# A change to a kernel

A Trainium2 kernel in raw Bass. Each change is traced through the code before it is run; then its result is given, and at the end why.

## The inputs

From the reference program:

~~~python
kernel_name = 'mk_gnn_preln_d4_gnn_r32_783b6a'
~~~

The reference program's inputs, by name, type and shape:

~~~text
x: float32 [3125, 160]
src: int32 [100000]
dst: int32 [100000]
edge_attr_10: float32 [100000, 10]
edge_attr_3: float32 [100000, 3]
edge_attr_4: float32 [100000, 4]
edge_attr_64: float32 [100000, 64]
edge_attr_8: float32 [100000, 8]
node_vec1: float32 [3125, 1]
L0_gnn_W_skip0: float32 [64, 96]
L0_gnn_W_skip1: float32 [32, 32]
L0_gnn_W_nl0: float32 [64, 64]
L0_gnn_W_nl1: float32 [32, 32]
L0_gnn_W_fc1: float32 [64, 64]
L0_gnn_W_fc2: float32 [64, 224]
L0_gnn_W_out_s: float32 [96, 96]
L0_gnn_W_out_v: float32 [128, 32]
L1_gnn_W_si0: float32 [64, 64]
L1_gnn_W_si1: float32 [32, 32]
L1_gnn_W_l1_0: float32 [64, 64]
L1_gnn_W_l1_1: float32 [32, 32]
L1_gnn_W_l2_00: float32 [64, 64]
L1_gnn_W_l2_10: float32 [32, 64]
L1_gnn_W_l2_01: float32 [64, 32]
L1_gnn_W_l2_11: float32 [32, 32]
L1_gnn_W_fc1: float32 [10, 100]
L1_gnn_W_fc2: float32 [100, 192]
L2_gnn_W1: float32 [64, 64]
L2_gnn_W2: float32 [32, 64]
L2_gnn_W3: float32 [64, 32]
L2_gnn_W4: float32 [32, 32]
L2_gnn_W5: float32 [32, 32]
L2_gnn_Ws: float32 [64, 64]
L2_gnn_Wv: float32 [32, 32]
L3_gnn_W_sc_s: float32 [64, 64]
L3_gnn_W_sc_v: float32 [32, 32]
L3_gnn_W1_s: float32 [64, 64]
L3_gnn_W1_v: float32 [32, 32]
L3_gnn_W2_s: float32 [96, 64]
L3_gnn_W2_v: float32 [96, 32]
L3_gnn_W3: float32 [96, 1]
L3_gnn_fcW1: float32 [8, 64]
L3_gnn_fcW2: float32 [64, 192]
~~~

## The kernel

This version passes the check below. Parts that the changes do not touch are left out, as marked.

~~~python
import math
from contextlib import ExitStack
import concourse.bass as bass
from concourse import mybir
F32 = mybir.dt.float32
I32 = mybir.dt.int32
I16 = mybir.dt.int16
BF16 = mybir.dt.bfloat16
ALU = mybir.AluOpType
ACT = mybir.ActivationFunctionType
AX_X = mybir.AxisListType.X
DVE, POOL, SP, ACTIVATION = mybir.EngineType.DVE, mybir.EngineType.Pool, mybir.EngineType.SP, mybir.EngineType.Activation
TENSOR = mybir.EngineType.PE
P = 128
NODES, EDGES = 3125, 100000
S0, V1 = 64, 32
NF = S0 + 3 * V1
BLOCKS = -(-NODES // P)
NPAD = BLOCKS * P
BIN = 32
BINS = NPAD // BIN
PAD_NODE = -(-NODES // BIN) * BIN
COLS = -(-EDGES // P)
GT = 8
FULL_BINS = PAD_NODE // BIN
MAX_TILES = (EDGES + FULL_BINS * (P - 1)) // P + 1
HALF = GT // 2
GROUPS = -(-MAX_TILES // GT)
TILES = GROUPS * GT
SLOTS = TILES * P
# ... lines 31 to 36 stand in the diff
RING = 2
PRODS = 4
A_EF, A_SH, A_IDX, A_KEY, A_W = 0, 64, 67, 68, 69
B_10, B_8, B_4, B_IDX, B_KEY, B_W = 0, 10, 18, 22, 23, 32
N_SCALED = 12 + 3
EPS = 1e-5
STORES = 5
assert BLOCKS % STORES == 0
ENDS = (0, 6, 12, 18, 22, BLOCKS)
# ... lines 46 to 57 stand in the diff
assert WORK >= 2 * PRODS * 416 + 2 * 512
PREP_FROM = SEGMENTS[2]
VEC_CUTS = (0, SEGMENTS[1] * CHUNK, COLS)
PAD_STEP = NODES // (P * GT)
COMPACT = (1, 2, 3)
RING_COLS = 2 * GT
RECORD = 4
LAG_FL = LAG_SC + 1
RECORDS = (GROUPS + 1) * PAIRS
TILE_MASK, COLUMN_MASK = 1023, 1023
assert TILES <= TILE_MASK and COLS <= COLUMN_MASK
# ... lines 69 to 71 left out
assert IN_FLIGHT < LANES and GT % LANES == 0 and HALF % LANES == 0
# ... lines 73 to 78 left out
        self.sem, self.base = sem, base
def wait(eng, signal, value):
    if is_static(value) and value <= 0:
        return
    if isinstance(signal, Signal):
        eng.wait_ge(signal.sem, value + signal.base)
    else:
        eng.wait_ge(signal, value)
def pipeline(eng, n, first, last, extra, body):
    for s in range(first):
        body(s, s // 2, s % 2)
    assert (n - first - last) % 2 == 0
    with eng.Fori(0, (n - first - last) // 2) as i:
        for u in range(first, first + 2):
            body(i * 2 + u, i + u // 2, u % 2)
    for s in range(n - last, n + extra):
        body(s, s // 2, s % 2)
def pairs(eng, a, b, body):
    assert a % 2 == 0 and b % 2 == 0
    with eng.Fori(0, (b - a) // 2) as i:
        for u in range(2):
            body(i * 2 + (a + u), i + a // 2, u)
# ... lines 101 to 176 left out
        return self.normed.get(step - lag, [])
def gnn_program(nc, t):
    ctx = ExitStack()
    with ctx:
        def sb(name, shape, dt=F32):
            return ctx.enter_context(nc.sbuf_tensor(name, shape, dt))
        def sem(name):
            return ctx.enter_context(nc.semaphore(name))
        rows_dram = [nc.dram_tensor("rows_a", (SLOTS, A_W), F32).ap(),
                     nc.dram_tensor("rows_b", (TCOLS * P * P, B_W), F32).ap()]
        given_dram = nc.dram_tensor("rows_given", (P * COLS + P, B_W), F32).ap()
        sorted_dram = nc.dram_tensor("rows_sorted", (P * COLS + P, B_W), F32).ap()
        guide_dram = nc.dram_tensor("tile_guide", (1, RECORDS * RECORD), I32).ap()
        release_dram = nc.dram_tensor("release", (1, 2 * HALVES), I32).ap()
        index_dram = nc.dram_tensor("columns", (P, COLS), I32).ap()
        first_node_dram = nc.dram_tensor("tile_first_node", (TCOLS * P,), F32).ap()
        table_dram = [nc.dram_tensor(f"table_{n}", (NPAD, NF), F32).ap() for n in range(4)]
        x = sb("x", [P, BLOCKS * NF])
        attr = sb("attr", [P, BLOCKS])
        side = sb("side", [P, BLOCKS * 192])
        acc = sb("acc", [P, BINS * 256])
        ident = sb("ident", [P, P])
        iota_bin = sb("iota_bin", [P, BIN])
        iota_bins = sb("iota_bins", [P, BINS])
        tile_bins = sb("tile_bins_row", [1, LEAD + TCOLS * P], I32)
        w1 = {0: sb("w1_0", [P, P]), 1: sb("w1_1", [P, 4, 100]), 3: sb("w1_3", [P, 2, P])}
        w2 = {0: sb("w2_0", [P, 2, 224]), 1: sb("w2_1", [P, 192]), 3: sb("w2_3", [P, 2, 192])}
        wsum = {0: sb("wsum_0", [P, 2, 4, LAYERS[0].out])}
# ... lines 205 to 208 left out
        first_node = acc[:, BINS * LAYERS[1].width:BINS * LAYERS[1].width + TCOLS * P]
        fold_at = BINS * LAYERS[1].width + TCOLS * P
        turned_w = acc[:, fold_at:fold_at + 8 * 192].rearrange("p (i c r) -> p i c r", i=8, c=2)
        onehot_at = fold_at + 8 * 192
        assert tail >= onehot_at + 2 * GT * BIN
        onehot = [acc[:, onehot_at + GT * BIN * q:onehot_at + GT * BIN * (q + 1)].rearrange("p (t b) -> p t b", t=GT) for q in range(2)]
        guide_at = onehot_at + 2 * GT * BIN
        assert guide_at % (2 * GT) == 0
        guide = acc[0:1, guide_at:guide_at + RECORDS * RECORD].bitcast(I32)
        index_at = guide_at + RECORDS * RECORD
        index_cols = -(-COLS // RING_COLS) * RING_COLS
        index = acc[:, index_at:index_at + index_cols].bitcast(I32)
        assert tail >= index_at + index_cols and LEAD + TCOLS * P >= 2 * HALVES
# ... lines 222 to 228 left out
        gath_flat = gath_all[:, :, :].rearrange("p t c -> p (t c)")
# ... lines 230 to 244 left out
        index_r = [small[:, 10 + q, 0:RING_COLS].bitcast(I32) for q in range(2)]
        flat_keys, flat_index, turned_index = (side[:, TCOLS * P * i:TCOLS * P * (i + 1)] for i in range(3))
# ... lines 247 to 255 left out
            return weight_banks(n, u)[h], 224 * h if n == 1 else 0
        used = [0]
        def carve(words):
            a = used[0]
            used[0] += words
            assert used[0] <= BINS * 256
            return acc[:, a:a + words]
        even = COLS + COLS % 2
        stage = [[carve(CHUNK * w) for _ in range(2)] for w in (A_W, B_W)]
        pos_r = [carve(CHUNK).bitcast(I32) for _ in range(2)]
        blank = [carve(GT * w) for w in (A_W, B_W)]
# ... lines 267 to 272 stand in the diff
        key_next = carve(COLS).bitcast(I32)
        key_f = carve(COLS)
        int_a, int_b = carve(COLS).bitcast(I32), carve(COLS).bitcast(I32)
        bin_h = [carve(even // 2).bitcast(BF16)[:, 0:COLS] for _ in range(2)]
        sh = carve(3 * COLS)
        sh2 = carve(3 * COLS)
        norm = carve(COLS)
        pos_f = carve(COLS)
        tri, ones = carve(P), carve(P)
        tri_h = carve(P // 2).bitcast(BF16)
        one_at = carve(BINS).bitcast(BF16)[:, 0:2 * BINS - 1]
        ntile, first_tile, bins_f, pad, total_row = (carve(BINS) for _ in range(5))
        zero, total, tiles_of, first_slot = (carve(1) for _ in range(4))
        total_i = carve(1).bitcast(I32)
        base = [carve(COLS) for _ in range(2)]
        marks = [work[:, i * (even // 2):(i + 1) * (even // 2)].bitcast(BF16)[:, 0:COLS] for i in range(MARKS)]
        prefix = work[:, MARKS * (even // 2):MARKS * (even // 2) + COLS]
        assert MARKS * (even // 2) + COLS <= WORK
        by_tile = carve(TCOLS * BINS)
        falls = carve(1)
        tile_id, tile_bin, tile_pad, passed = (carve(TCOLS) for _ in range(4))
        tab = carve(TCOLS * 4).rearrange("p (c k) -> p c k", k=4)
        span, edge_i, some = carve(3), carve(3).bitcast(I32), carve(1)
        steps_of, advance = carve(2), carve(1)
        fours = carve(HALVES)
        rows_f, rows_i = carve(TCOLS * P), carve(TCOLS * P).bitcast(I32)
        release_row = carve(2 * HALVES).bitcast(I32)
        reached = [prefix[:, i * (HALVES // 2):(i + 1) * (HALVES // 2)].bitcast(BF16) for i in range(TCOLS)]
        assert HALVES % 2 == 0 and TCOLS * HALVES // 2 <= COLS
# ... lines 302 to 334 left out
        s_turned = sem("s_turned")
        s_index = sem("s_index")
        s_indexd = sem("s_indexd")
        s_pos = [sem(f"s_pos{o}") for o in range(2)]
        s_falls = sem("s_falls")
        s_flag_sum = sem("s_flag_sum")
        s_flag = sem("s_flag")
        s_starts = sem("s_starts")
        s_nodes_of = sem("s_nodes_of")
        s_stage = [[sem(f"s_stage{o}{q}") for q in range(2)] for o in range(2)]
        s_fill = [sem(f"s_fill{o}") for o in range(2)]
# ... lines 346 to 352 stand in the diff
        def signals(names, n):
            return {k: Signal(sem(f"s_{k}_{n}"), 0) for k in names.split()}
        s_p = [signals("stat var root rstd h side ht hts m tab td0 td1", 0)] + [signals("", n) for n in (1, 2, 3)]
        s_e = [signals("rows0 rows1" + (" zero" if n else "") + (" tr tc m1 hid w prod" if n != 2 else ""), n) for n in range(4)]
        s_c = [signals({0: "t1 sig t2"}.get(n, ""), n) for n in range(4)]
        in_lane = [16 * len(range(j, COLS, LANES)) for j in range(LANES)]
        by_column = [s_e[n] for n in COMPACT]
        for names, where, each in (("bn mean h side", s_p[1:], BLOCKS), ("ht hts m tab", (s_p[1], s_p[3]), BLOCKS),
                                   ("oh", s_e, GROUPS), ("sel", s_e, 2 * GROUPS), ("key", s_e[1:], GROUPS), ("td", s_p[1:], 16 * STORES),
                                   ("gt0 gt1 gt2 gt3", s_e[0:1], 0), ("arrived_tiles", s_e[0:1], 0),
                                   ("gc0", by_column, in_lane[0]), ("gc1", by_column, in_lane[1]), ("gc2", by_column, in_lane[2]),
# ... lines 364 to 370 left out
        s_p[1]["guess"] = Signal(sem("s_guess"), 0)
        s_newton = sem("s_newton")
        for k, first in (("root", 2), ("rstd", 1)):
            shared = sem(f"s_{k}")
            for n in range(first, 4):
                s_p[n][k] = Signal(shared, sum(len(steps[i].batches) for i in range(first - 1, n - 1)))
# ... lines 377 to 386 left out
        for half in range(2):
# ... lines 388 to 416 left out
        def rows_a(q):
            flat = rows[q][:, :, :].rearrange("p t c -> p (t c)")
            return flat[:, 0:GT * 64], flat[:, GT * 64:GT * A_W].rearrange("p (t c) -> p t c", t=GT)
        def rows_b(q):
            return rows[q][:, :, :].rearrange("p t c -> p (t c)")[:, 0:GT * B_W]
        def scratch(i):
            return small[:, i, :]
        RSTD, NMR = 0, 1
        def xj(j, n=1):
            return x[:, bass.ds(j * NF, n * NF)]
        def sj(j):
# ... lines 428 to 442 stand in the diff
                skip_runtime_bounds_check_because="bins and columns of tiles")
            bins = [nc.s_assert_within(v, 0, BINS - 1, skip_runtime_bounds_check_because="bins") for v in record[0:2]]
            return bins + list(record[2:4])
        def ring_column(column):
            return gath_flat[:, bass.ds((column & (RING_COLS - 1)) * NF, NF)]
        block = ctx.enter_context(nc.Block())
        @block.sync
        def _(sp):
            sp.dma_start(key_i[0], t["skey"]).then_inc(s_src, 16)
            sp.dma_start(sh, t["edge_attr_3"]).then_inc(s_vec, 16)
            sp.dma_start(key_i[1], t["dkey"][0:P * COLS].rearrange("(p c) -> p c", p=P)).then_inc(s_dst, 16)
            sp.dma_start(key_next, t["dkey"][1:P * COLS + 1].rearrange("(p c) -> p c", p=P)).then_inc(s_dst, 16)
            def stage_rows(c, half, q):
                wait(sp, s_scat[q], half * (16 * CHUNK))
                sp.sem_inc(s_apart["sp"], 1)
                sp.dma_start(stage[0][q], t["rows_a"][:, bass.ds(c * (CHUNK * A_W), CHUNK * A_W)]).then_inc(s_stage[0][q], 16)
            def given(c, half, q):
                if within(c, CHUNKS):
                    wait(sp, s_given[q], half * 16)
                    sp.sem_inc(s_apart["sp"], 1)
                    sp.dma_start(stage[1][q], t["rows_b"][:, bass.ds(c * (CHUNK * B_W), CHUNK * B_W)]).then_inc(s_stage[1][q], 16)
                if within(c - 1, CHUNKS):
                    wait(sp, s_fill[1], c * 2)
                    sp.sem_inc(s_apart["sp"], 1)
                    sp.dma_start(given_dram[0:P * COLS, :].rearrange("(p c) w -> p (c w)", p=P)[:, bass.ds((c - 1) * (CHUNK * B_W), CHUNK * B_W)],
                                 stage[1][1 - q]).then_inc(s_given[1 - q], 16)
            for c in range(2):
                stage_rows(c, 0, c)
# ... lines 471 to 475 left out
            sp.dma_start(flat_keys[:, 0:whole].bitcast(I32).rearrange("p (b e) -> p b e", e=P),
                         skeys[0:whole, :].rearrange("(b p) e -> p b e", p=P)).then_inc(s_skeys, 16)
            sp.dma_start(flat_keys[0:COLS - whole, whole:whole + P].bitcast(I32), skeys[whole:COLS, :]).then_inc(s_skeys, 16)
            sp.wait_ge(s_init, 16)
            step = 0
            for c in range(2, SEGMENTS[1]):
                for _ in range(GIVEN_FIRST + 1 if c == 2 else GIVEN_EACH):
                    given(step, step // 2, step % 2)
                    step += 1
                stage_rows(c, c // 2, c % 2)
            for step in range(step, CHUNKS + 1):
                given(step, step // 2, step % 2)
            def tables(n, parts):
                S, m = s_p[n], BLOCKS // STORES
                for i in parts:
                    wait(sp, S["h"] if n == 2 else S["tab"], m * (i + 1))
                    sp.dma_start(table_dram[n].rearrange("(j p) c -> p j c", p=P)[:, m * i:m * (i + 1), :],
                                 table[:, m * i * NF:m * (i + 1) * NF].rearrange("p (j c) -> p j c", j=m)).then_inc(S["td"].sem, 16)
            def edge_rows(n):
                S, L = s_e[n], LAYERS[n]
                o, w = (0, A_W) if L.rowsA else (1, B_W)
                if n == 0:
                    for q in range(2):
                        sp.wait_ge(s_scat[q], 16 * CHUNK * (CHUNKS // 2))
                src = rows_dram[o].rearrange("(g p t) c -> p g (t c)", p=P, t=GT)
                def body(g, half, q):
                    if not L.compact:
                        wait(sp, S["arrived_tiles"], g * 2 - 2)
                        sp.sem_inc(s_apart["sp"], 1)
                    wait(sp, S["sel"], g * 2 - 2)
                    sp.sem_inc(s_apart["sp"], 1)
                    if L.mlp:
                        wait(sp, S["tr"], g - 1)
                    sp.sem_inc(s_apart["sp"], 1)
                    if L.rowsA:
                        one = src[:, bass.ds(g, 1), :].rearrange("p g (t c) -> p (g t) c", t=GT)
# ... lines 512 to 514 left out
                    else:
                        sp.dma_start(rows_b(q).unsqueeze(1), src[:, bass.ds(g, 1), :]).then_inc(S[f"rows{q}"].sem, 16)
# ... lines 517 to 527 left out
                pairs(sp, 2, GROUPS, body)
            sp.wait_ge(s_out_rows, 2)
            records = guide_dram.rearrange("a (i r) -> a i r", r=RECORD)
            pairs_of = rows_i.rearrange("p (i h) -> p i h", h=2)
            with nc.allow_non_contiguous_dma(reason="a record per pair of tiles"):
                sp.dma_start(records[:, 0:LAG_FL, 0:2], pairs_of[2:3, 0:LAG_FL, :]).then_inc(s_written, 16)
                sp.dma_start(records[:, LAG_FL:, 0:2], pairs_of[2:3, 0:RECORDS - LAG_FL, :]).then_inc(s_written, 16)
                sp.dma_start(records[:, :, 2:4], pairs_of[3:4, 0:RECORDS, :]).then_inc(s_written, 16)
            sp.dma_start(first_node_dram.rearrange("(a c) -> a c", a=1), rows_f[1:2, :]).then_inc(s_written, 16)
            sp.dma_start(release_dram[:, :], release_row[0:1, :]).then_inc(s_written, 16)
            sp.wait_ge(s_starts, 1)
# ... lines 539 to 550 stand in the diff
            sp.dma_start(release, release_dram[:, :]).then_inc(s_nodes_of, 16)
            tables(1, range(STORES - 1))
            wait(sp, s_c[0]["trn"], BLOCKS)
            sp.dma_start(guide, guide_dram[:, :]).then_inc(s_nodes_of, 16)
            sp.wait_ge(s_placed, 1)
            sp.wait_ge(s_indexd, 16)
            sp.dma_start(index[:, 0:COLS], index_dram[:, :]).then_inc(s_nodes_of, 16)
            sp.dma_start(first_node, first_node_dram.rearrange("(a c) -> a c", a=1).to_broadcast([P, TCOLS * P])).then_inc(s_nodes_of, 16)
            sp.wait_ge(s_lz, 1)
            for dst, src in late:
                sp.dma_start(dst, src).then_inc(s_lw, 16)
# ... lines 562 to 574 left out
            for q in range(2):
                wait(sp, s_p[0][f"td{q}"], 16 * ((BLOCKS + 1 - q) // 2))
            for n in range(1, 4):
                wait(sp, s_p[n]["td"], 16 * STORES)
        @block.gpsimd
        def _(pool):
            for o, w in enumerate((A_W, B_W)):
                pool.memset(blank[o], 0.0).then_inc(s_blank, 1)
            pool.wait_ge(s_blank, 2)
            for o, (w, k) in enumerate(((A_W, A_KEY), (B_W, B_KEY))):
                pool.memset(blank[o].rearrange("p (t c) -> p t c", t=GT)[:, :, k:k + 1], -1.0).then_inc(s_blank, 1)
            for o, k in enumerate((A_IDX, B_IDX)):
                pool.iota(blank[o].rearrange("p (t c) -> p t c", t=GT)[:, :, k].bitcast(I32), pattern=[[PAD_STEP, GT]], base=0,
# ... lines 588 to 600 left out
            pool.iota(tile_id, pattern=[[P, TCOLS]], base=0, channel_multiplier=1,
# ... lines 602 to 604 left out
            pool.affine_select(out=ident[:, :], in_=ident[:, :], compare_op=ALU.not_equal, fill=1.0, base=0,
                               pattern=[[-1, P]], channel_multiplier=1)
            pool.affine_select(out=tri_h, in_=tri_h, compare_op=ALU.is_gt, fill=0.0, base=0,
                               pattern=[[1, P]], channel_multiplier=-1)
            pool.affine_select(out=tri, in_=tri, compare_op=ALU.is_gt, fill=0.0, base=0,
# ... lines 610 to 626 left out
                   (w2s[:, :], 1 / math.sqrt(96.0) / 8), (w2v[:, :], math.sqrt(3.0 / 128) / R3 / math.sqrt(32.0))]
            assert len(fac) + len(sum_factors(0)) == N_SCALED
            for i, (m, f) in enumerate(fac + sum_factors(0)):
                wait(pool, s_wf, i)
                pool.tensor_scalar(m, m, f, None, ALU.mult).then_inc(s_wf, 1)
            pool.wait_ge(s_wf, N_SCALED)
            pool.wait_ge(s_init, 16)
            def scatter(c, half, q):
                pool.wait_ge(s_fill[0], c * 4 + 4)
                pool.sem_inc(s_apart["pool"], 1)
                for u in range(CHUNK):
# ... lines 638 to 647 stand in the diff
                skip_runtime_bounds_check_because="a count of edges")
            with pool.If(flag != 0):
                pool.wait_ge(s_pos[1], 1)
                pool.wait_ge(s_indexd, 16)
                pool.dma_start(sorted_dram[P * COLS:, :], blank[1][:, 0:B_W]).then_inc(s_gd, 16)
                pool.wait_ge(s_gd, 16)
                with pool.Fori(0, CHUNKS) as c:
                    pool.dma_start(stage[1][0], given_dram[0:P * COLS, :].rearrange("(p c) w -> p (c w)", p=P)[:, bass.ds(c * (CHUNK * B_W), CHUNK * B_W)]).then_inc(s_gd, 16)
                    pool.tensor_copy(pos_r[0], pos_i[1][:, bass.ds(c * CHUNK, CHUNK)]).then_inc(s_gp, 1)
                    pool.wait_ge(s_gp, c + 1)
                    pool.sem_inc(s_apart["pool"], 1)
                    pool.wait_ge(s_gd, c * (16 + 16 * CHUNK) + 32)
                    pool.sem_inc(s_apart["pool"], 1)
                    for u in range(CHUNK):
                        pool.indirect_dma_start(
                            sorted_dram[:, :], bass.IndirectOffsetOnAxis(ap=pos_r[0][:, u:u + 1], axis=0),
                            stage[1][0][:, u * B_W:(u + 1) * B_W], None).then_inc(s_gd, 16)
                    pool.wait_ge(s_gd, c * (16 + 16 * CHUNK) + (32 + 16 * CHUNK))
                ordered = 16 + CHUNKS * (16 + 16 * CHUNK)
                with pool.Fori(0, CHUNKS) as c:
                    with nc.allow_non_contiguous_dma(reason="one word per edge"):
                        pool.dma_start(index_dram[:, bass.ds(c * CHUNK, CHUNK)].unsqueeze(2),
                                       sorted_dram[bass.ds(c * (CHUNK * P), CHUNK * P), B_IDX:B_IDX + 1].bitcast(I32)
# ... lines 671 to 673 left out
                ordered += 16 * CHUNKS
                with pool.Fori(0, TCOLS * P // GT) as c:
                    _, start = nc.values_load_multi_w_load_instructions(
                        starts_row[0:1, bass.ds(c * GT, GT)], engines=(POOL,),
                        min_val=0, max_val=P * COLS, skip_runtime_bounds_check_because="clamped to the number of edges")
                    for w in range(GT):
                        pool.dma_start(tiles_b[:, bass.ds(c, 1), w, :], sorted_dram[bass.ds(start[w], P), :].unsqueeze(1)).then_inc(s_gd, 16)
# ... lines 681 to 684 left out
            def newton(i):
                a, b = steps[0].batches[i]
                y, v, some = small[:, RSTD, a:b], small[:, 2, a:b], small[:, 3, a:b]
                wait(pool, s_p[1]["guess"], i + 1)
# ... lines 689 to 692 left out
                for _ in range(3):
# ... lines 694 to 698 left out
                pool.tensor_tensor(small[:, NMR, a:b], some, y, ALU.mult).then_inc(s_p[1]["rstd"].sem, 1)
            for n in range(4):
                L, S = LAYERS[n], s_e[n]
                if n:
# ... lines 703 to 714 left out
                    elif n == 2:
                        for j in range(BLOCKS):
                            if j and j % (BLOCKS // STORES) == 0:
                                cleared(j // (BLOCKS // STORES) - 1)
                            wait(pool, s_p[2]["h"], j + 1)
                            pool.tensor_tensor(xj(j), xj(j), table[:, j * NF:(j + 1) * NF], ALU.add).then_inc(s_p[2]["side"].sem, 1)
# ... lines 721 to 727 left out
                if n:
                    wait(pool, s_p[n]["td"], 16 * STORES)
                else:
                    for q in range(2):
                        wait(pool, s_p[n][f"td{q}"], 16 * ((BLOCKS + 1 - q) // 2))
# ... lines 733 to 741 left out
                def body(g, half, q, n=n, L=L, S=S):
                    wait(pool, S[f"rows{q}"], (half + 1) * (32 if n == 0 else 16))
                    first, w = (GT * 64 + A_IDX - A_SH, A_W - A_SH) if L.rowsA else (B_IDX, B_W)
                    flat = rows[q][:, :, :].rearrange("p t c -> p (t c)")
                    for u in range(GT):
# ... lines 747 to 750 left out
                        pool.indirect_dma_start(
                            gath[q][:, u, :], None, table_dram[n][:, :],
                            bass.IndirectOffsetOnAxis(ap=flat[:, u * w + first:u * w + first + 1].bitcast(I32), axis=0)).then_inc(S[f"gt{u % LANES}"].sem, 16)
# ... lines 754 to 763 left out
                def columns(r, half, q, n=n, S=S):
                    def copy(k, slot):
                        pool.tensor_copy(index_r[slot], index[:, bass.ds(k * RING_COLS, RING_COLS)]).then_inc(S["copied"].sem, 1)
# ... lines 767 to 769 left out
                    if not is_static(r) or r:
                        _, free = nc.values_load_multi_w_load_instructions(
                            release[0:1, bass.ds(r * 4 + ((HALVES if n == 2 else 0) - 4), 4)], engines=(POOL,), min_val=1, max_val=TILES,
                            skip_runtime_bounds_check_because="counts of tiles, one or more")
# ... lines 774 to 776 left out
                    for u in range(count):
# ... lines 778 to 784 left out
                        pool.indirect_dma_start(
                            gath_all[:, u, :], None, table_dram[n][:, :],
                            bass.IndirectOffsetOnAxis(ap=index_r[q][:, u:u + 1], axis=0)).then_inc(S[f"gc{u % LANES}"].sem, 16)
# ... lines 788 to 790 left out
                if not L.compact:
                    pipeline(pool, GROUPS, 2, 2, 0, body)
                else:
                    pool.wait_ge(s_nodes_of, 16 * NODE_LOADS)
                    pipeline(pool, -(-COLS // RING_COLS), 2, 1 if (-(-COLS // RING_COLS)) % 2 else 2, 0, columns)
            wait(pool, s_p[3]["side"], BLOCKS)
            for i in range(STORES - 1):
# ... lines 798 to 802 left out
                cosine, sine = (small[:, k, a:b].unsqueeze(2).to_broadcast([P, b - a, NF]) for k in (4, 5))
# ... lines 804 to 810 left out
        def _(act):
            act.wait_ge(s_blank, 6)
            act.dma_start(given_dram[P * COLS:, :], blank[1][:, 0:B_W]).then_inc(s_empty, 16)
            act.dma_start(rows_dram[0].rearrange("(g p t) c -> p g (t c)", p=P, t=GT),
                          blank[0].unsqueeze(1).to_broadcast([P, GROUPS, GT * A_W])).then_inc(s_init, 16)
# ... lines 816 to 820 left out
            def complete(c, half, q):
                wait(act, s_stage[1][q], half * 16 + 16)
                st = stage[1][q].rearrange("p (u c) -> p u c", c=B_W)
                at = bass.ds(c * CHUNK, CHUNK)
                act.activation(st[:, :, B_IDX:B_IDX + 1].bitcast(I32), key_i[0][:, at].unsqueeze(2),
                               ACT.Copy).then_inc(s_fill[1], 1)
                act.activation(st[:, :, B_KEY:B_KEY + 1], key_i[1][:, at].unsqueeze(2), ACT.Copy).then_inc(s_fill[1], 1)
            def prep_first():
                S = s_p[0]
# ... lines 830 to 832 left out
                def body(j, half, q):
                    if within(j, BLOCKS):
                        wait(act, S["ht"], j - 1)
                        act.activation(hbuf[q][:, :], xj(j), ACT.Relu, bias=small[:, NMR, bass.ds(j, 1)],
                                       scale=small[:, RSTD, bass.ds(j, 1)]).then_inc(S["h"].sem, 1)
                    if within(j - 2, BLOCKS):
                        wait(act, S["m"], j - 1)
                        wait(act, S[f"td{q}"], half * 16 - 16)
                        act.activation(trow[q][:, :], bank(6 + q, P, 0, NF), ACT.Copy).then_inc(S["tab"].sem, 1)
                        wait(act, S["tab"], j - 1)
                        act.dma_start(table_dram[0].rearrange("(j p) c -> p j c", p=P)[:, bass.ds(j - 2, 1), :],
                                      trow[q][:, :].unsqueeze(1)).then_inc(S[f"td{q}"].sem, 16)
                return body
            def fill(c, half, q):
                wait(act, s_stage[0][q], half * 16 + 16)
                st = stage[0][q].rearrange("p (u c) -> p u c", c=A_W)
                at = bass.ds(c * CHUNK, CHUNK)
                act.activation(st[:, :, A_SH:A_SH + 3],
                               sh[:, bass.ds(c * (3 * CHUNK), 3 * CHUNK)].rearrange("p (u c) -> p u c", c=3),
                               ACT.Copy).then_inc(s_fill[0], 1)
                act.activation(st[:, :, A_IDX:A_IDX + 1].bitcast(I32), key_i[1][:, at].unsqueeze(2),
                               ACT.Copy).then_inc(s_fill[0], 1)
                act.activation(st[:, :, A_KEY:A_KEY + 1], key_f[:, at].unsqueeze(2), ACT.Copy).then_inc(s_fill[0], 1)
                act.activation(pos_r[q], pos_i[0][:, at], ACT.Copy).then_inc(s_fill[0], 1)
            act.wait_ge(s_src, 16)
            act.wait_ge(s_dst, 32)
            act.wait_ge(s_pos[0], 1)
            done = 0
            for c in range(SEGMENTS[1]):
                fill(c, c // 2, c % 2)
                if c == 1:
                    roots(1)
                if c:
                    for _ in range(GIVEN_FIRST if c == 1 else GIVEN_EACH):
                        complete(done, done // 2, done % 2)
# ... lines 868 to 888 stand in the diff
                        prep_step(step + v, at, v)
            for c in range(PREP_FROM, PREP_FROM + 2):
                fill_and_prep(c, c // 2, c % 2)
            last = PREP_FROM + (BLOCKS - 1) // 2 // 2 * 2
# ... lines 893 to 901 stand in the diff
                hrows = 100 if n == 1 else P
                if n and L.mlp:
                    wait(act, s_p[n]["td"], 16 * STORES)
                def turned(g, S=S, tcols=tcols):
                    wait(act, S["tr"], g + 1)
                    act.activation(attrT[:, 0:tcols], bank(0, P, 0, tcols), ACT.Copy).then_inc(S["tc"].sem, 1)
                def hidden(g, q, n=n, S=S, hrows=hrows):
                    wait(act, S["m1"], g + 1)
                    if n == 0:
                        out, made = hid_t(0, q), bank(1, P, 0, 512)
                    else:
# ... lines 913 to 918 left out
                def select(g, h, q, n=n, L=L, S=S):
# ... lines 920 to 922 left out
                    for t in range(HALF * h, HALF * h + HALF):
                        if n == 0:
                            hot, e, kinds = sel[q][:, t, 0:BIN], rows_a(q)[1][:, t, 0:3], ((0, 128), (1, 160), (2, 192))
                        else:
                            hot, e = onehot[q][:, t, :], rows_b(q)[:, t * B_W + B_4:t * B_W + B_4 + 4]
# ... lines 928 to 940 left out
                pipeline(act, GROUPS, 2, 2, 0, body)
                T = s_p[n + 1] if n < 3 else None
# ... lines 943 to 985 left out
                def sines(i):
                    act.wait_ge(s_trig, 2 * i + 1)
                    part = slice(ENDS[i], ENDS[i + 1])
                    act.activation(scratch(4)[:, part], scratch(2)[:, part], ACT.Sin)
                    act.activation(scratch(5)[:, part], scratch(3)[:, part], ACT.Sin).then_inc(s_trig, 1)
# ... lines 991 to 1007 left out
        def _(dve):
# ... lines 1009 to 1014 left out
            def statistics():
                S = s_p[0]
                with dve.Fori(0, BLOCKS) as j:
                    dve.bn_stats(stats[:, bass.ds(j, 1), :].rearrange("p j c -> p (j c)"), xj(j)).then_inc(S["stat"].sem, 1)
# ... lines 1019 to 1031 left out
            def prep_first():
                S = s_p[0]
# ... lines 1034 to 1041 left out
                pipeline(dve, BLOCKS, 3, 2, 2, body)
# ... lines 1043 to 1049 left out
            def vectors(i, step):
# ... lines 1051 to 1060 left out
                elif step == 3:
                    link(dve.tensor_tensor(sh3[:, a:b, :], sh3[:, a:b, :], norm[:, a:b].unsqueeze(2).to_broadcast([P, b - a, 3]),
# ... lines 1063 to 1073 left out
            def bases(o):
# ... lines 1075 to 1101 left out
                cuts = (0, SEGMENTS[1] * CHUNK, BANK, COLS)
# ... lines 1103 to 1107 left out
            def tiles(o):
# ... lines 1109 to 1111 left out
                for c in range(TCOLS):
                    link(dve.tensor_scalar(bins_f, first_tile, tile_id[:, c:c + 1], 0.0, ALU.is_le, ALU.add,
                                           accum_out=tile_bin[:, c:c + 1]))
                if o == 0:
# ... lines 1116 to 1119 left out
                    link(dve.tensor_copy(tile_bins[0:1, LEAD + BANK:LEAD + TCOLS * P], bank(1, 1, 0, TCOLS * P - BANK)))
# ... lines 1121 to 1123 left out
                shape = [P, TCOLS, BINS]
                of_tile = by_tile.rearrange("p (c b) -> p c b", c=TCOLS)
                link(dve.tensor_tensor(first_tile, first_tile, ntile, ALU.add))
                link(dve.tensor_tensor(of_tile, first_tile.unsqueeze(1).to_broadcast(shape),
                                       tile_id.unsqueeze(2).to_broadcast(shape), ALU.is_le))
                link(dve.tensor_tensor(of_tile, of_tile, pad.unsqueeze(1).to_broadcast(shape), ALU.mult))
# ... lines 1130 to 1137 left out
                for c in range(TCOLS):
# ... lines 1139 to 1142 left out
                dve.tensor_copy(starts_row[0:1, BANK:TCOLS * P], bank(1, 1, 0, TCOLS * P - BANK)).then_inc(s_starts, 1)
                dve.tensor_copy(rows_f[0:4, 0:BANK], bank(0, 4, 0, BANK))
                dve.tensor_copy(rows_f[0:4, BANK:TCOLS * P], bank(1, 4, 0, TCOLS * P - BANK))
                dve.tensor_copy(rows_i[0:4, 0:BANK], bank(0, 4, 0, BANK))
                dve.tensor_copy(rows_i[0:4, BANK:TCOLS * P], bank(1, 4, 0, TCOLS * P - BANK)).then_inc(s_out_rows, 1)
# ... lines 1148 to 1151 left out
            def turn_keys():
                dve.wait_ge(s_skeys, 32)
                whole = COLS // P * P
                dve.tensor_copy(flat_index[:, 0:whole], flat_keys[:, 0:whole].bitcast(I32))
                dve.tensor_copy(flat_index[0:COLS - whole, whole:whole + P], flat_keys[0:COLS - whole, whole:whole + P].bitcast(I32)).then_inc(s_flat, 1)
                dve.wait_ge(s_turned, 1)
                dve.tensor_copy(turned_index[:, 0:BANK].bitcast(I32), bank(0, P, 0, BANK))
                dve.tensor_copy(turned_index[:, BANK:COLS].bitcast(I32), bank(1, P, 0, COLS - BANK)).then_inc(s_index, 1)
# ... lines 1160 to 1187 left out
            def segment(i):
                a, b = SEGMENTS[i] * CHUNK, SEGMENTS[i + 1] * CHUNK
# ... lines 1190 to 1216 left out
            dve.wait_ge(s_fill[0], 4 * CHUNKS)
            dve.wait_ge(s_written, 16 * WRITTEN)
            link(dve.memset(acc[:, placing:], 0.0))
            for n in range(4):
                L, S, C = LAYERS[n], s_e[n], s_c[n]
                o = 0 if L.rowsA else 1
                if n:
                    wait(dve, S["zero"], 1)
                else:
                    dve.wait_ge(s_placed, 1)
                    link(dve.memset(acc[:, 0:placing], 0.0))
                if n != 2:
                    for q in range(2):
                        link(dve.memset(sel[q][:, :, 32:128], 0.0))
                if n:
                    dve.wait_ge(s_nodes_of, 16 * NODE_LOADS)
                if n == 2:
                    dve.wait_ge(s_lw, 16 * len(late))
                    for m, f in sum_factors(2):
                        ins = dve.tensor_scalar(m, m, f, None, ALU.mult)
                    ins.then_inc(s_lf, 1)
                    for i in range(4):
                        dve.wait_ge(s_fold, i + 1)
                        ins = dve.tensor_copy(turned_w[0:96, 2 * i:2 * i + 2, :, :],
                                              bank(i, 96, 0, 384).rearrange("p (i c r) -> p i c r", i=2, c=2))
                        ins.then_inc(s_lf, 1)
# ... lines 1243 to 1256 left out
                def select(g, half, q, n=n, L=L, S=S):
# ... lines 1258 to 1261 left out
                    else:
                        r = rows_b(q).rearrange("p (t c) -> p t c", c=B_W)
                        e0, e1 = r[:, :, B_4], r[:, :, B_4 + 1:B_4 + 4]
                        key = small[:, 7 + q, 0:GT]
                        dve.tensor_tensor(key, r[:, :, B_KEY], first_node[:, bass.ds(g * GT, GT)],
                                          ALU.subtract).then_inc(S["key"].sem, 1)
                        wait(dve, S["key"], g + 1)
                    nodes = iota_bin[:, :].unsqueeze(1).to_broadcast([P, GT, BIN])
# ... lines 1270 to 1275 left out
                    dve.tensor_tensor(hot, nodes, key.unsqueeze(2).to_broadcast([P, GT, BIN]),
                                      ALU.is_equal).then_inc(S["oh"].sem, 1)
                def flush(i, u, bins, n=n, L=L, S=S):
                    b = (u - L.lag_fl) % 2
                    wait(dve, S["sc"], i * 2 - (2 * L.lag_fl - 2))
                    for h in range(2):
                        wait(dve, S["fl"], i * 2 - (2 * L.lag_fl - h))
                        sums = acc[:, bass.ds(bins[h] * L.width, L.width)]
                        dve.tensor_tensor(sums, sums, bank(6 + b, P, 256 * h, 256 * h + L.width),
                                          ALU.add).then_inc(S["fl"].sem, 1)
                def products(i, g, u, half, q, record, n=n, L=L, S=S):
                    nv = (L.wcols - 128) // V1
                    if L.compact:
# ... lines 1289 to 1291 left out
                        for h in range(2):
# ... lines 1293 to 1295 left out
                            ps = bass.AP(work, at, [[WORK, P], [NF, 2], [1, S0]])
                            dve.tensor_tensor(ps, wt[:, 0:128].rearrange("p (w c) -> p w c", w=2),
                                              one[:, 0:S0].unsqueeze(1).to_broadcast([P, 2, S0]), ALU.mult)
                            pv = bass.AP(work, at + S0, [[WORK, P], [NF, nv], [V1, 3], [1, V1]])
                            ins = dve.tensor_tensor(pv, wt[:, 128:L.wcols].rearrange("p (w m) -> p w m", w=nv)
                                                    .unsqueeze(2).to_broadcast([P, nv, 3, V1]),
                                                    one[:, S0:NF].rearrange("p (c m) -> p c m", c=3)
                                                    .unsqueeze(1).to_broadcast([P, nv, 3, V1]), ALU.mult)
# ... lines 1304 to 1312 left out
                    ps = bass.AP(work, at, [[WORK, P], [L.row, 2], [352 if n == 0 else NF, 2], [1, S0]])
                    dve.tensor_tensor(ps, wt[:, :, 0:128].rearrange("p h (w c) -> p h w c", w=2),
                                      two[:, :, 0:S0].unsqueeze(2).to_broadcast([P, 2, 2, S0]), ALU.mult)
                    for h in range(2):
                        pv = bass.AP(work, at + L.row * h + S0, [[WORK, P], [96 if n == 0 else NF, nv], [V1, 3], [1, V1]])
                        ins = dve.tensor_tensor(pv, wt[:, h, 128:L.wcols].rearrange("p (w m) -> p w m", w=nv)
                                                .unsqueeze(2).to_broadcast([P, nv, 3, V1]),
                                                two[:, h, S0:NF].rearrange("p (c m) -> p c m", c=3)
                                                .unsqueeze(1).to_broadcast([P, nv, 3, V1]), ALU.mult)
                    ins.then_inc(S["prod"].sem, 1)
                def edges(g, half, q, n=n, L=L, o=o, select=select, flush=flush, products=products):
                    if n == 0:
                        _, bins = nc.values_load_multi_w_load_instructions(
                            tile_bins[0:1, bass.ds(g * GT + (LEAD - 2 * L.lag_fl), GT)], engines=(DVE,), min_val=0, max_val=BINS - 1,
                            skip_runtime_bounds_check_because="counts of at most BINS bins, less one")
# ... lines 1328 to 1340 left out
                pipeline(dve, GROUPS, 2, 2, 1, edges)
                T = s_p[n + 1] if n < 3 else None
                def turn_sums(j, n=n, L=L, C=C):
# ... lines 1344 to 1346 left out
                    if n % 2:
                        dve.tensor_copy(by_kind(sumT[q][0:96, 1, :])[:, 0], by_bin(bank(at, 96, 0, 512))[:, 0])
                        for i in range(3):
                            part = slice(V1 * i, V1 * i + V1)
                            ins = dve.tensor_copy(by_kind(sumT[q][part, 1, :])[:, 1], by_bin(pb[at][part, 0:512])[:, 1 + i])
# ... lines 1352 to 1377 left out
                def gated(j, C=C):
# ... lines 1379 to 1381 left out
                    dve.tensor_tensor(trow[q][:, 64:NF].rearrange("p (c m) -> p c m", c=3),
                                      tmp[q][:, 96:192].rearrange("p (c m) -> p c m", c=3),
                                      gate[q][:, 64:96].unsqueeze(1).to_broadcast([P, 3, V1]),
# ... lines 1385 to 1392 left out
                def guess(i, T=T):
                    a, b = steps[0].batches[i]
                    v, y = small[:, 2, a:b], small[:, RSTD, a:b].bitcast(I32)
                    wait(dve, T["mean"], b)
                    link(dve.tensor_scalar(v, moments[:, a:b, 1], EPS, None, ALU.add))
                    link(dve.tensor_scalar(y, v.bitcast(I32), 1, None, ALU.arith_shift_right))
# ... lines 1399 to 1430 left out
                def turned_out(i):
# ... lines 1432 to 1438 left out
                    link(dve.tensor_tensor(sc, sc, sine.unsqueeze(2).to_broadcast(shape), ALU.mult))
                    link(dve.tensor_tensor(xs, xs, sc, ALU.add))
                    link(dve.tensor_tensor(conv[:, :, 1:NF + 1], conv[:, :, 1:NF + 1],
                                           cosine.unsqueeze(2).to_broadcast(shape), ALU.mult))
# ... lines 1443 to 1445 left out
                if n == 2:
                    wait(dve, s_p[2]["side"], BLOCKS)
# ... lines 1448 to 1471 left out
        def _(pe):
            pe.wait_ge(s_const, 1)
            def prep_first():
                S = s_p[0]
# ... lines 1476 to 1495 left out
                pipeline(pe, BLOCKS, 3, 2, 1, body)
# ... lines 1497 to 1517 left out
            def rows_of_tiles(o):
                pe.wait_ge(s_tiletab, o + 1)
                count = 4 if o else 1
                for c in range(TCOLS):
# ... lines 1522 to 1524 left out
                if o:
                    for c in range(TCOLS):
                        ins = pe.matmul(bank(2, 1, 0, HALVES), one_at[:, BINS - 1:BINS], reached[c], start=c == 0, stop=c == TCOLS - 1)
                ins.then_inc(s_tilerows, 1)
            def turn_keys():
                pe.wait_ge(s_flat, 1)
                for c in range(TCOLS):
# ... lines 1532 to 1547 left out
            rank(0, 0, SEGMENTS[1] * CHUNK)
# ... lines 1549 to 1551 left out
            rank(0, SEGMENTS[1] * CHUNK, SEGMENTS[2] * CHUNK)
# ... lines 1553 to 1560 left out
            rank(0, SEGMENTS[2] * CHUNK, COLS)
# ... lines 1562 to 1569 left out
            for n in range(4):
# ... lines 1571 to 1573 left out
                if n != 2:
                    wait(pe, s_p[n]["side"], BLOCKS)
                    wait(pe, s_p[n]["tab"], BLOCKS)
# ... lines 1577 to 1665 left out
                def edges(g, half, q, n=n, L=L, S=S, turn=turn, hidden=hidden, weights=weights, sums=sums):
# ... lines 1667 to 1684 left out
                pipeline(pe, GROUPS, 2, 2, 1 if L.mlp else 0, edges)
# ... lines 1686 to 1691 left out
                T = s_p[n + 1] if n < 3 else None
# ... lines 1693 to 1740 left out
def kernel(**inputs):
# ... lines 1742 to 1747 left out
    def rows_of(parts, width):
        rows = np.concatenate([np.asarray(inputs[k]) for k in parts], axis=1)
# ... lines 1750 to 1753 left out
    arrays = {
# ... lines 1755 to 1760 left out
        "rows_b": rows_of(["edge_attr_10", "edge_attr_8", "edge_attr_4"], B_W),
# ... lines 1762 to 1765 left out
    t = {k: nc.dram_tensor(f"in_{k}", a.shape, mybir.dt.from_np(a.dtype), kind="ExternalInput").ap()
         for k, a in arrays.items()}
    t["out"] = nc.dram_tensor("out_x", (NPAD, NF), F32, kind="ExternalOutput").ap()
# ... lines 1769 to 1773 left out
~~~

## The check

Each version is built for the chip and then run in the instruction-level simulator with its race detector on. The run must end, and the outputs must be finite and agree with the reference within bounds. A version can fail by a data race, a semaphore race, a deadlock, NaN or inf, wrong values, a read of memory that it has not written, or a refusal by the build. The simulator fills memory that was never written with NaN and refuses most reads of bytes that still belong to an earlier tile. The race detector takes semaphore waits and drains, with what follows from them, as order. Queue order serves between TensorE's matmuls and transposes, except in the row-tile case below; on another engine it does not order a compute instruction's write after an earlier compute instruction's read, whatever the distance. It also counts as data races, when nothing orders them, two engines on one PSUM bank and 32-partition quadrant, reads included; two matmuls from different row tiles of one tiling mode into one bank and quadrant; and two Pool instructions in which different Q7 cores both read or both write the same 16 partitions, the cores being counted from each operand's start partition. A wait on an engine's compute instruction covers its earlier compute instructions. Most reads of SBUF or PSUM bytes last written under another tensor's name are refused, padding included.

## Change 1, to the kernel above

~~~diff
--- before.py
+++ after.py
@@ -31,6 +31,7 @@
 CHUNK = 23
 CHUNKS = COLS // CHUNK
 TCOLS = -(-TILES // P)
+B_WIDTH = 32
 PAIRS = GT // 2
 LAG_SC = 2
 LEAD = 6
@@ -46,12 +47,14 @@
 R2, R3 = math.sqrt(2.0), math.sqrt(3.0)
 assert COLS % CHUNK == 0 and CHUNKS % 2 == 0 and GROUPS % 2 == 0
 SEGMENTS = (0, 8, 18, CHUNKS)
-COPY_FROM = 6
-BEHIND = 2
+BLOCKS_FROM = 10
+BLOCK_LANES = 64
+BLOCK_STEPS = GT * (P // BLOCK_LANES)
 GIVEN_FIRST, GIVEN_EACH = 10, 4
-assert COPY_FROM + BEHIND == SEGMENTS[1] and GIVEN_FIRST + GIVEN_EACH * (SEGMENTS[1] - 2) == CHUNKS
-SPREAD = TCOLS * P // (CHUNKS - COPY_FROM)
-assert SPREAD * (CHUNKS - COPY_FROM) == TCOLS * P and SPREAD % (2 * GT) == 0
+assert BLOCKS_FROM >= SEGMENTS[1] + 2 and BLOCKS_FROM % 2 == 0 and BLOCKS_FROM + BLOCK_STEPS + 2 <= CHUNKS
+assert GIVEN_FIRST + GIVEN_EACH * (SEGMENTS[1] - 2) == CHUNKS
+ROW_GROUPS = TCOLS * P // GT
+assert BLOCK_LANES * B_WIDTH <= 2 * GT * NF
 MARKS, PREFIXES, AHEAD = 8, 4, 4
 BANK = 512
 WORK = 2 * PRODS * 320 + 2 * 1024
@@ -267,6 +270,7 @@
         pos_i = [None, carve(COLS).bitcast(I32)]
         unsorted = carve(1).bitcast(I32)
         starts_row = carve(TCOLS * P).bitcast(I32)
+        block_at = carve(GT).bitcast(I32)
         placing = used[0]
         pos_i[0] = carve(COLS).bitcast(I32)
         key_i = [carve(COLS).bitcast(I32) for _ in range(2)]
@@ -346,7 +350,9 @@
         s_given = [sem(f"s_given{q}") for q in range(2)]
         s_empty = sem("s_empty")
         s_scat = [sem(f"s_scat{q}") for q in range(2)]
-        s_copy = [sem("s_copy_sp"), sem("s_copy_act")]
+        s_blocks = sem("s_blocks")
+        s_block = sem("s_block")
+        s_copy = sem("s_copy")
         s_placed = sem("s_placed")
         s_gp = sem("s_gp")
         s_gd = sem("s_gd")
@@ -428,15 +434,8 @@
             return side[:, bass.ds(j * 192, 192)]
         skeys = t["skey"].rearrange("p c -> (p c)").rearrange("(c p) -> c p", p=P)
         tiles_b = rows_dram[1].rearrange("(g p t) c -> p g t c", p=P, t=GT)
-        def copy_tiles(eng, kind, part, c):
-            for v in range(0, SPREAD // 2, GT):
-                u = part * (SPREAD // 2) + v
-                _, start = nc.values_load_multi_w_load_instructions(
-                    starts_row[0:1, bass.ds((c - COPY_FROM) * SPREAD + u, GT)], engines=(kind,),
-                    min_val=0, max_val=P * COLS, skip_runtime_bounds_check_because="clamped to the number of edges")
-                for w in range(GT):
-                    eng.dma_start(tiles_b[:, bass.ds((c - COPY_FROM) * (SPREAD // GT) + u // GT, 1), w, :],
-                                  given_dram[bass.ds(start[w], P), :].unsqueeze(1)).then_inc(s_copy[part], 16)
+        def block_buffer():
+            return gath_flat[0:ROW_GROUPS, 0:BLOCK_LANES * B_W]
         def pair_record(kind, i):
             _, record = nc.values_load_multi_w_load_instructions(
                 guide[0:1, bass.ds(i * RECORD, RECORD)], engines=(kind,), min_val=0, max_val=COLS - 1,
@@ -539,12 +538,16 @@
             for q in range(2):
                 sp.wait_ge(s_given[q], 16 * (CHUNKS // 2))
             sp.wait_ge(s_empty, 16)
-            def rows_and_tiles(c, half, q):
-                stage_rows(c, half, q)
-                copy_tiles(sp, SP, 0, c - BEHIND)
-            pairs(sp, SEGMENTS[1], CHUNKS, rows_and_tiles)
-            for c in range(CHUNKS - BEHIND, CHUNKS):
-                copy_tiles(sp, SP, 0, c)
+            sp.dma_start(block_at[0:ROW_GROUPS, :], starts_row[0:1, :].rearrange("a (g t) -> (a g) t", t=GT)).then_inc(s_blocks, 16)
+            def store_block(i):
+                t, lane = i // 2, BLOCK_LANES * (i % 2)
+                sp.wait_ge(s_block, 16 * (i + 1))
+                sp.dma_start(tiles_b[lane:lane + BLOCK_LANES, :, t, :].rearrange("l g c -> g l c"),
+                             block_buffer().rearrange("g (l c) -> g l c", c=B_W)).then_inc(s_copy, 16)
+            for c in range(SEGMENTS[1], CHUNKS):
+                stage_rows(c, c // 2, c % 2)
+                if 0 <= c - 2 - BLOCKS_FROM < BLOCK_STEPS:
+                    store_block(c - 2 - BLOCKS_FROM)
             edge_rows(0)
             wait(sp, s_e[0]["fl"], TILES)
             sp.wait_ge(s_written, 16 * WRITTEN)
@@ -638,10 +641,27 @@
                     pool.indirect_dma_start(
                         rows_dram[0][:, :], bass.IndirectOffsetOnAxis(ap=pos_r[q][:, u:u + 1], axis=0),
                         stage[0][q][:, u * A_W:(u + 1) * A_W], None).then_inc(s_scat[q], 16)
-            pipeline(pool, CHUNKS, 2, 0, 0, scatter)
+            def gather_block(i):
+                t, lane = i // 2, BLOCK_LANES * (i % 2)
+                if i == 0:
+                    pool.wait_ge(s_blocks, 16)
+                    pool.wait_ge(s_empty, 16)
+                    for q in range(2):
+                        pool.wait_ge(s_given[q], 16 * (CHUNKS // 2))
+                wait(pool, s_copy, 16 * i)
+                pool.indirect_dma_start(block_buffer(), None, given_dram[:, :],
+                                        bass.IndirectOffsetOnAxis(ap=block_at[0:ROW_GROUPS, t:t + 1], axis=0),
+                                        element_offset=lane * B_W).then_inc(s_block, 16)
+            for c in range(2):
+                scatter(c, 0, c)
+            pairs(pool, 2, BLOCKS_FROM, scatter)
+            for c in range(BLOCKS_FROM, CHUNKS):
+                scatter(c, c // 2, c % 2)
+                if c - BLOCKS_FROM < BLOCK_STEPS:
+                    gather_block(c - BLOCKS_FROM)
             for q in range(2):
                 pool.wait_ge(s_scat[q], 16 * CHUNK * (CHUNKS // 2))
-                pool.wait_ge(s_copy[q], 16 * TCOLS * P // 2)
+            pool.wait_ge(s_copy, 16 * BLOCK_STEPS)
             pool.wait_ge(s_flag, 1)
             _, (flag,) = nc.values_load_multi_w_load_instructions(
                 unsorted[0:1, 0:1], engines=(POOL,), min_val=0, max_val=P * COLS,
@@ -868,21 +888,14 @@
                         done += 1
             assert done == CHUNKS
             act.wait_ge(s_pos[0], 2)
-            act.wait_ge(s_empty, 16)
-            for q in range(2):
-                act.wait_ge(s_given[q], 16 * (CHUNKS // 2))
-            act.wait_ge(s_starts, 1)
-            def fill_and_copy(c, half, q):
-                fill(c, half, q)
-                copy_tiles(act, ACTIVATION, 1, c - BEHIND)
-            pairs(act, SEGMENTS[1], SEGMENTS[2], fill_and_copy)
+            pairs(act, SEGMENTS[1], SEGMENTS[2], fill)
             act.wait_ge(s_pos[0], 3)
             act.wait_ge(s_nodes, 32)
             act.wait_ge(s_index, 1)
             act.dma_start(index_dram[:, :], turned_index[:, 0:COLS].bitcast(I32)).then_inc(s_indexd, 16)
             prep_step = prep_first()
             def fill_and_prep(c, half, q):
-                fill_and_copy(c, half, q)
+                fill(c, half, q)
                 step, at = (c - PREP_FROM) * 2, (c - PREP_FROM)
                 for v in range(2):
                     if not is_static(c) or step + v < BLOCKS + 2:
@@ -893,9 +906,7 @@
             pairs(act, PREP_FROM + 2, last, fill_and_prep)
             for c in range(last, last + 2):
                 fill_and_prep(c, c // 2, c % 2)
-            pairs(act, last + 2, CHUNKS, fill_and_copy)
-            for c in range(CHUNKS - BEHIND, CHUNKS):
-                copy_tiles(act, ACTIVATION, 1, c)
+            pairs(act, last + 2, CHUNKS, fill)
             for n in range(4):
                 L, S, C = LAYERS[n], s_e[n], s_c[n]
                 tcols = 512 if n == 0 else 256
~~~

### Trace

1. The hunks in order.
   - Constants: `B_WIDTH`, `BLOCKS_FROM`, `BLOCK_LANES`, `BLOCK_STEPS` and `ROW_GROUPS` come in; `COPY_FROM`, `BEHIND` and `SPREAD` go.
   - `block_at = carve(GT)` is placed in `acc` before `placing`.
   - Semaphores: `s_blocks`, `s_block` and one `s_copy` replace the pair.
   - `copy_tiles` becomes `block_buffer()`, a view of `gath_flat`.
   - SP: one DMA spreads `starts_row` into `block_at`; `store_block` writes `tiles_b`.
   - Pool: `gather_block` reads `given_dram` indirectly; the scatter loop is split.
   - ACT: the copy work and its waits on `s_empty`, `s_given` and `s_starts` go.

2. Constants. COLS = 782 and CHUNKS = 34. MAX_TILES = 879, GROUPS = 110, TILES = 880, TCOLS = 7. ROW_GROUPS = 896 / 8 = 112 and BLOCK_STEPS = 8 * 2 = 16. The asserts give 10 >= 10, 10 even, 10 + 16 + 2 = 28 <= 34, and 10 + 4 * 6 = 34. The buffer needs 64 * 32 = 2048 words against 2 * 8 * 160 = 2560. B_WIDTH equals B_W. All hold.

3. Space in `acc`, limit 25600 words.
   - Stage 3174 + 1472, `pos_r` 46, `blank` 808, `pos_i[1]` 782, `unsorted` 1, `starts_row` 896 and `block_at` 8 come to 7187.
   - `pos_i[0]` to `key_f` add 3910, giving 11097; the int pair and `bin_h` add 2346, giving 13443.
   - `sh`, `sh2`, `norm` and `pos_f` add 6256, giving 19699.
   - `tri` to `total_i` add 925, giving 20624; `base` adds 1564 and `by_tile` 700, giving 22888.
   - The small tables, with `fours` at 196 words, bring it to 23151; the rows and release add 2184, giving 25335.
   - That leaves 265 words (1060 bytes per partition). Eight is even, so later view parity is unchanged. It fits.

4. Is `block_at` written before it is read? DVE writes row 0 of `starts_row` and ends with `.then_inc(s_starts, 1)`. SP has `sp.wait_ge(s_starts, 1)` before this hunk, then issues the DMA with `s_blocks` +16. Pool waits for 16 at i == 0. The name is `acc` throughout, and partitions 0 to 111 are covered, exactly those the gather uses. This is ordered.

5. Is the source view legal? `starts_row[0:1, :].rearrange("a (g t) -> (a g) t", t=GT)` merges a unit partition dim with a free dim, giving [[8, 112], [1, 8]] elements within one partition. The one-row partition-step rule in the Trainium skill (SBUF) is stated for compute engines. Its DMA page warns that the partition comes from dim 0 and that later dims do not step partitions; no later dim steps partitions here, but dim 0 does not step a row. Flat reading gives tile g*8+t at `block_at[g, t]`, the wanted value. The printed lines do not show whether the builder keeps the unit dim apart. This stays a risk without a demonstrated refusal.

6. The gather. The out operand is 112 x 2048 words, the index `block_at[0:112, t:t+1]`, the source `given_dram[:, :]` with rows of 32 words. Each index fetches 64 consecutive rows, starting at start + 0 or start + 64. Starts are clamped to 100096; the last row is 100096 + 64 + 63 = 100223, and the tensor has 100224 rows. The actual accesses are in bounds. The length comes from the output rather than from the source row, and `element_offset` shifts the base; the Trainium skill does not say whether the builder accepts that. The source bytes are written by `given` (Pool waits 272 on each `s_given[q]`) and by the blank tail (`s_empty` 16). Columns 24 to 31 come from the full-width `rows_b` stage or from the zeroed blank.

7. The store. Step i uses t = i // 2 and lane 0 or 64. The destination `tiles_b[lane:lane+64, :, t, :]` permutes to 112 x 64 x 32, and the source splits to the same shape. The word at (g, l) is given row start[g*8+t] + lane + l, which the old code put at lane p of tile (g, w). All eight t and both halves give 16 stores covering every row of every tile. There are 7168 runs over 16 engines, 448 each, far below 65,535. Values agree.

8. Buffer reuse. Gather i waits `s_copy` >= 16*i, so stores 0 to i-1 have landed; store i waits `s_block` >= 16*(i+1). At i = 0 the copy wait is skipped; at i = 1 it is 16; at i = 15 it is 240. Only one gather and one store are ever outstanding, so no increment from a later DMA can satisfy an earlier wait. Pool's final wait is 256 = 16 * 16, and the layer-0 gathers into `gath` stand behind it on Pool. This chain closes both overwrite directions and the counter ambiguity.

9. Could SP and Pool wait on each other? SP stages 8, 9, 10 and 11; stage 12 needs scatter 10. Pool issues scatter 10, then gather 0, so stage 12 proceeds and `store_block(0)` gets its 16. Pool issues scatter 11, then waits 16 on `s_copy`; SP reaches store 0 without scatter 12. Stage 13 needs scatter 11, already issued. In the middle, gather 8 at c = 18 needs store 7 at SP c = 19, whose stage needs scatter 17. Last, gather 15 at c = 25 needs store 14 at c = 26, whose stage needs scatter 24. There is no cycle.

10. Pool's split loop. Scatters 0 and 1 are static, `pairs(pool, 2, 10, ...)` gives 2 to 9, and static ones follow to 33. Half values match the old pipeline, with 17 * 23 increments per parity.

11. Removed ACT waits. They guarded reads of `starts_row` and `given_dram`, which ACT no longer does. `fill` keeps `s_stage[0][q]` and the `s_pos[0]` waits; the `index_dram` store keeps `s_index`; prep keeps its own `ht`, `m`, `td` and `tab`. No remaining printed ACT access depended on the dropped ones.

12. Lifetimes. DVE's `memset(acc[:, placing:])` misses `block_at`, which is below `placing`. The second memset waits for `s_placed`. Its increment is in left-out Pool lines, after the printed wait on all stores. The flag branch rewrites `tiles_b` only after `s_copy` 256. Whether another tensor user touches `gath_all` during the setup is in left-out lines; no printed one does.

13. Weighing. Counts, data placement, reuse and progress close. The riskiest new access is the indirect gather into `gath_flat` of 2048 words per index. Its bounds close on the 100224 rows and its ordering on `wait(pool, s_copy, 16 * i)`. The residual danger is a build refusal of the regrouped SBUF source or of the wide gather, which nothing printed establishes. The forecast is a pass.

Verdict before the run: it passes the check (chance of passing: 66 in 100).

### Result

The version was refused by the build.

~~~text
AssertionError: Cannot rearrange SBTensorHandle or PSumTensorHandle across different partitions
  line 1780, in kernel: gnn_program(nc, t)
  line 448, in gnn_program: @block.sync
  line 541, in _: sp.dma_start(block_at[0:ROW_GROUPS, :], starts_row[0:1, :].rearrange("a (g t) -> (a g) t", t=GT)).then_inc(s_blocks, 16)
~~~

## Trying a fix

The build stops at line 541, while `@block.sync` is being traced. The added DMA regroups `starts_row[0:1, :]` with "a (g t) -> (a g) t". That source has one partition holding 896 words, and the pattern puts 112 values of g into dim 0, the partition dimension of an SBUF view. The message refuses a rearrange across partitions. Step 5 named this only as a risk. The destination `block_at[0:ROW_GROUPS, :]` needs eight words on each of 112 partitions, so a repair has to move the row without splitting an SBUF partition in a view. A DRAM tensor between them does this: the row goes out flat, and the DRAM side is regrouped on the way back. The second DMA must wait for the first, and Pool for both. The other printed SBUF rearranges regroup free dimensions only.

~~~diff
--- before.py
+++ after.py
@@ -194,4 +194,5 @@
         index_dram = nc.dram_tensor("columns", (P, COLS), I32).ap()
         first_node_dram = nc.dram_tensor("tile_first_node", (TCOLS * P,), F32).ap()
+        block_starts_dram = nc.dram_tensor("block_starts", (TCOLS * P,), I32).ap()
         table_dram = [nc.dram_tensor(f"table_{n}", (NPAD, NF), F32).ap() for n in range(4)]
         x = sb("x", [P, BLOCKS * NF])
@@ -539,5 +540,7 @@
                 sp.wait_ge(s_given[q], 16 * (CHUNKS // 2))
             sp.wait_ge(s_empty, 16)
-            sp.dma_start(block_at[0:ROW_GROUPS, :], starts_row[0:1, :].rearrange("a (g t) -> (a g) t", t=GT)).then_inc(s_blocks, 16)
+            sp.dma_start(block_starts_dram.rearrange("(a c) -> a c", a=1), starts_row[0:1, :]).then_inc(s_blocks, 16)
+            sp.wait_ge(s_blocks, 16)
+            sp.dma_start(block_at[0:ROW_GROUPS, :], block_starts_dram.rearrange("(g t) -> g t", t=GT)).then_inc(s_blocks, 16)
             def store_block(i):
                 t, lane = i // 2, BLOCK_LANES * (i % 2)
@@ -645,5 +648,5 @@
                 t, lane = i // 2, BLOCK_LANES * (i % 2)
                 if i == 0:
-                    pool.wait_ge(s_blocks, 16)
+                    pool.wait_ge(s_blocks, 32)
                     pool.wait_ge(s_empty, 16)
                     for q in range(2):
~~~

The SBUF source keeps its single partition, and only DRAM is regrouped, so the refusal should go. `s_blocks` now reaches 32: SP waits for 16 between the two DMAs, and Pool waits for 32 before gather 0. No word of `acc` and no semaphore is added. What the refusal may have hidden is the Pool gather of 2048 words per index with `element_offset`, or a left-out setup user of `gath_all`. These leave a moderate risk. Chance of passing: 69 in 100.

The patched version failed with a data race.

~~~text
RaceCondition: Single-core race (core 0)
WRITE(sel_0) without proper synchronization with prior op READ(sel_0) that updates s_td0_0 to 208, but this WRITE only waited on s_td0_0 >= 192. The prior op is SDMA packets on HWDGE queue of Activation (qActDynamicHW) engines 0,1,2,3,4,5,6,7,8,9,10,11,12,13,14,15 (#27 on engine 0).
Prior Instruction I-6205 : ACT DMACopy wait:S[s_tab_0]>=25 out=[dt.float32@table_0_set+491520:[[160, 128], [1, 160]]] in=[dt.float32@sel_0_set+352:[[1792, 128], [1, 160]]] queue=qActDynamicHW mode=Copy oob_is_err=True cce_op=AluOpType.bypass single_packet=False ant_dge_precooked=True  update:S[s_td0_0]+=16
Current Instruction I-11441 : DVE Memset wait:S[s_chain]>=90 out=[dt.float32@sel_0_set+32:[[1792, 128], [224, 8], [1, 96]]] mode=Const constant=0  update:S[s_chain]++1
~~~

### A second try, on top of the first

The run shows that the refusal is gone; a race that it hid now shows. For n == 0, DVE's `dve.memset(sel[q][:, :, 32:128], 0.0)` overwrites `sel_0`, from which ACT's last even `trow` store still reads. With 25 BLOCKS that is the thirteenth store, so `s_td0_0` must reach 208. ACT waits only for `half * 16 - 16` = 192 before making that row, and DVE inherits no more. By the same arithmetic the last odd store needs 192 on td1, where ACT waited for 176. Before the change, later ACT-queue copies followed these reads in each ring, and Pool's `s_copy[1]` wait likely carried that order to DVE through `s_placed`. Removing `copy_tiles` from ACT set it off. DVE must wait for both final counts before the memset.

~~~diff
--- before.py
+++ after.py
@@ -1239,4 +1239,6 @@
                 else:
                     dve.wait_ge(s_placed, 1)
+                    for q in range(2):
+                        wait(dve, s_p[0][f"td{q}"], 16 * ((BLOCKS + 1 - q) // 2))
                     link(dve.memset(acc[:, 0:placing], 0.0))
                 if n != 2:
~~~

The new waits are 208 and 192, the full counts that Pool and SP already use, so every `trow` store has landed before DVE touches `sel`. ACT issues those stores before its layer 0, and they need nothing from DVE's layer 0, so no cycle appears. No semaphore or space is added. What could remain is another access in left-out lines that leaned on the removed ACT or SP copies, or a value fault past this point. Chance of passing: 77 in 100.

The patched version passed the check.

The run confirms that both faults are gone under the check; the patched version was not run on a chip. The patch cures them and keeps the change. The waits also stand before `memset(acc[:, 0:placing], 0.0)`, which the message does not concern; standing between it and the memset of `sel`, they would order the race just as well. The message named only `s_td0_0`, so the td1 wait is not proven by itself. The path through `s_placed` rests on left-out lines, as the try's "likely" admits.

## Why change 1 failed

The builder refuses a `rearrange` of an SBTensorHandle or PSumTensorHandle that regroups across the partition dimension, and a size of 1 earns no exception. That rule comes from the first message; before the change, no printed line regrouped `starts_row`. On DRAM there is no partition dimension.

The second fault has another rule. A DMA goes on reading its SBUF source until it is done, so a write over that source has to be ordered after its reads, by a wait for the full completion count or by something else that comes after those reads. Within one ring, a later packet's write comes after an earlier packet's read. Later copies on the same ACT queue could therefore stand in for the waits on the table stores, once they spread over the same engines and Pool waited for them. The change took ACT's share of the tile copies off its queue, leaving all tile stores to SP, and so took that substitute away. The route from Pool's wait to DVE likely runs through `s_placed`, whose increment is in left-out lines. The two added waits state the order directly.

On a chip. The build refuses this version, so no program exists and nothing reaches a chip.

The trace in hindsight. Step 5 had the right expression and its pattern, and noted that dim 0 "does not step a row", but left it as "a risk without a demonstrated refusal". It gave too little weight to the doubt about a unit partition dimension, and step 13 forecast a pass.

The printed code pointed the other way. SBUF views such as `rows_i.rearrange("p (i h) -> p i h", h=2)` keep `p` alone in front, and values needed in another layout, such as the guide's records, go through DRAM first.

Step 11 looked only at the waits that ACT lost, and not at the order that its removed DMAs had given to others. Steps 12 and 13 then closed lifetimes and reuse without asking what still put the `trow` stores before DVE's memset of `sel`. The second run shows that nothing did for the last even store.

Step 6's doubt about a gather of 2048 words per index with `element_offset` was unfounded: the patched version keeps that gather and passes. The sums in steps 6, 7 and 8 recount correctly.

To carry over. When a change spreads one SBUF row over many partitions, check whether the `rearrange` on the SBUF side groups the partition axis with a free axis, even at size 1. This builder refuses it, and the regrouping can be done on a DRAM view. When a change removes DMAs from a queue, also ask which earlier reads on that queue were ordered only by the wait on the removed ones.
